# A change to a kernel

A Trainium2 kernel in Tile. Each change is traced through the code before it is run; then its result is given, and at the end why.

## The inputs

From the reference program:

~~~python
kernel_name = 'mk_decoder_preln_d2_seqx_r8_2ca469'
~~~

The reference program's inputs, by name, type and shape:

~~~text
x: float32 [8, 256, 256]
ctx_2048: float32 [8, 64, 256]
mask_BxSx4224_bf0: bool [8, 256, 528]
L0_attn_wq: float32 [256, 256]
L0_attn_bq: float32 [256]
L0_attn_wk: float32 [256, 256]
L0_attn_bk: float32 [256]
L0_attn_wv: float32 [256, 256]
L0_attn_bv: float32 [256]
L0_attn_wo: float32 [256, 256]
L0_attn_bo: float32 [256]
L0_xattn_wq: float32 [256, 256]
L0_xattn_wk: float32 [256, 256]
L0_xattn_wv: float32 [256, 256]
L0_xattn_wo: float32 [256, 256]
L0_ffn_router_weight: float32 [8, 256]
L0_ffn_w_in: float32 [8, 1024, 256]
L0_ffn_w_out: float32 [8, 256, 512]
L0_ffn_bias: float32 [256]
L1_attn_Wq: float32 [16, 256, 16]
L1_attn_bq: float32 [16, 16]
L1_attn_Wk: float32 [4, 256, 16]
L1_attn_bk: float32 [4, 16]
L1_attn_Wv: float32 [4, 256, 16]
L1_attn_bv: float32 [4, 16]
L1_xattn_Wq: float32 [256, 256]
L1_xattn_bq: float32 [256]
L1_xattn_Wkv: float32 [256, 512]
L1_xattn_bkv: float32 [512]
L1_xattn_Wp: float32 [256, 256]
L1_xattn_bp: float32 [256]
L1_ffn_w_router: float32 [256, 16]
L1_ffn_we1: float32 [16, 256, 128]
L1_ffn_we3: float32 [16, 256, 128]
L1_ffn_we2: float32 [16, 128, 256]
L1_ffn_ws1: float32 [256, 512]
L1_ffn_ws3: float32 [256, 512]
L1_ffn_ws2: float32 [512, 256]
~~~

## The kernel

This version passes the check below. Parts that the changes do not touch are left out, as marked.

~~~python
from contextlib import ExitStack
import numpy as np
import concourse.bass as bass
import concourse.tile as tile
from concourse import mybir
from concourse._compat import with_exitstack
from concourse.masks import make_causal_mask, make_identity
F32 = mybir.dt.float32
F32R = mybir.dt.float32r
BF16 = mybir.dt.bfloat16
F16 = mybir.dt.float16
U32 = mybir.dt.uint32
I32 = mybir.dt.int32
U16 = mybir.dt.uint16
U8 = mybir.dt.uint8
AF = mybir.ActivationFunctionType
ALU = mybir.AluOpType
AX = mybir.AxisListType
PSUM = bass.MemoryType.PSUM
DRAM = bass.MemoryType.DRAM
P = 128
B, S, D = 8, 256, 256
M = 64
H, HD = 16, 16
GQ = 4
G = 4
GT = B * S // G
NT = GT // P
BG = B // G
KD = D // P
E0, K0, H0 = 8, 2, 512
E1, K1, H1, HS1 = 16, 4, 128, 512
EPS = 1e-5
MASKED = -1e30
ROUND = 1.5 * 2.0**23
TWO_1024 = float(np.array([1024, 1024], np.float16).view(np.float32)[0])
LN255 = float(np.log(255.0))
LN_UP = float(np.log(16384.0))
PAIRS = ((0, 0), (0, 1), (1, 0))
VP = 3 * HD + 1
@with_exitstack
def decoder(ctx: ExitStack, tc: tile.TileContext, t: dict, out: bass.AP):
    nc = tc.nc
    const = ctx.enter_context(tc.tile_pool(name="const", bufs=1))
    raws = ctx.enter_context(tc.tile_pool(name="weights", bufs=2))
    xp = ctx.enter_context(tc.tile_pool(name="resid", bufs=1))
    shared = ctx.enter_context(tc.tile_pool(name="shared", bufs=2))
    small = ctx.enter_context(tc.tile_pool(name="small", bufs=4))
    dram_rows = ctx.enter_context(tc.tile_pool(name="rows", bufs=1, space=DRAM))
    dram = ctx.enter_context(tc.tile_pool(name="scratch", bufs=2, space=DRAM))
    split_pool = ctx.enter_context(ExitStack())
    ws = [None]
    def open_split(name, bufs):
        ws[0] = split_pool.enter_context(tc.tile_pool(name=f"split_{name}", bufs=bufs))
# ... lines 55 to 57 left out
    def open_psum(phase, name, same=(), **banks):
        of_tag.clear()
        for tag, bufs in banks.items():
            psum[tag] = phase.enter_context(
                tc.tile_pool(name=f"ps_{tag}_{name}", bufs=bufs, space=PSUM)
            )
        of_tag.update({tag: "mm" for tag in same})
    def in_psum(tag, shape, name, dtype=F32):
        tag = of_tag.get(tag, tag)
        return psum[tag].tile(shape, dtype, tag=tag, name=name)
    def bank(tag):
        return psum["sc"].tile([P, 512], F32, tag="sc", name=f"sc_{tag}")
    def turned(shape, name, dtype=F32):
        return in_psum("tp", shape, name, dtype)
    def product(shape, name):
        return in_psum("mm", shape, name)
    flip = [0]
    def evacuate(dst, src):
        flip[0] ^= 1
        if flip[0]:
            nc.vector.tensor_copy(dst, src)
        else:
            nc.scalar.copy(dst, src)
# ... lines 81 to 83 left out
    for g in range(G):
        xg = xp.tile([P, NT, D], F32, tag=f"x{g}", name=f"x{g}")
        nc.sync.dma_start(xg, x_tok[g])
        xs.append(xg)
    def load_rows(dst, src):
        n = src.shape[-1]
        view = dst.rearrange("p (k n) -> p k n", n=n)
        nc.sync.dma_start(view, src.rearrange("(k p) n -> p k n", p=P))
        return view
    def load_row(name, src):
        row = const.tile([P, src.shape[-1]], F32, tag=name, name=name)
        nc.sync.dma_start(row, src.partition_broadcast(P))
        return row
    def load_cols(name, src):
        cols = const.tile(list(src.shape), F32, tag=name, name=name)
        nc.sync.dma_start(cols, src)
        return cols
    def high(dst, src, scale=1.0, bias=None):
        if bias is not None:
            nc.scalar.activation(dst, src, AF.Identity, bias=bias, scale=float(scale))
        elif scale != 1.0:
            nc.scalar.mul(dst, src, float(scale))
        else:
            nc.scalar.copy(dst, src)
    def low(dst, src, h, scale=1.0, bias=None):
        h = h.bitcast(F32)
        if bias is not None:
            assert scale == 1.0
            nc.vector.scalar_tensor_tensor(dst, src, bias, h, ALU.add, ALU.subtract)
        elif scale != 1.0:
            nc.vector.scalar_tensor_tensor(dst, src, float(scale), h, ALU.mult, ALU.subtract)
        else:
            nc.vector.tensor_tensor(dst, src, h, ALU.subtract)
    def load_split(name, src, scale=1.0):
        n = src.shape[-1]
        raw = raws.tile([P, KD, n], F32, tag="raw", name=f"raw_{name}", bufs=2)
        nc.sync.dma_start(raw, src.rearrange("(k p) n -> p k n", p=P))
        h = ws[0].tile([P, KD, n], F32R, tag="ws", name=f"{name}_h")
        l = ws[0].tile([P, KD, n], F32R, tag="ws", name=f"{name}_l")
        high(h, raw, scale)
        low(l, raw, h, scale)
        return h, l
# ... lines 126 to 133 left out
    ident = const.tile([P, P], F32, tag="ident", name="ident")
    make_identity(nc, ident)
    causal = raws.tile([P, P], F32, tag="raw", name="causal", bufs=2)
    make_causal_mask(nc, causal, MASKED)
    ident4 = const.tile([P, 4, P], BF16, tag="ident4", name="ident4")
    nc.gpsimd.tensor_copy(ident4, ident.unsqueeze(1).to_broadcast([P, 4, P]))
    ident_bf = ident4[:, 0]
    causal4 = const.tile([P, 4, P], BF16, tag="causal4", name="causal4")
    nc.gpsimd.tensor_copy(causal4, causal.unsqueeze(1).to_broadcast([P, 4, P]))
    causal_bf = causal4[:, 0]
    ones = const.tile([P, P], BF16, tag="ones", name="ones")
    nc.vector.memset(ones, 1.0)
    earlier = const.tile([P, P], BF16, tag="earlier", name="earlier")
    nc.vector.tensor_scalar(earlier, causal, MASKED / 2, None, ALU.is_le)
    blank = const.tile([P, 2, D + 4], F32, tag="blank", name="blank")
    nc.vector.memset(blank.bitcast(I32), 1 << 20)
    nc.gpsimd.memset(blank[:, :, :D], 0.0)
    minus_half = const.tile([P, NT], F32, tag="minus_half", name="minus_half")
    nc.gpsimd.memset(minus_half, -0.5)
    pos_i = const.tile([P, S], I32, tag="pos_i", name="pos_i")
    nc.gpsimd.iota(pos_i, pattern=[[1, S]], base=0, channel_multiplier=0)
    pos = const.tile([P, S], F32, tag="pos", name="pos")
    nc.vector.tensor_copy(pos, pos_i)
    region = const.tile([P, E1], F32, tag="region", name="region")
    nc.vector.tensor_scalar(region, pos[:, :E1], float(B * S), None, ALU.mult)
    def load_context(pool, name):
        kv = pool.tile([M, B, D], F32, tag="ctx_kv", name=f"ctx_kv_{name}", bufs=1)
        nc.sync.dma_start(kv, t["ctx"].rearrange("b m d -> m b d"))
        ct = pool.tile([P, KD, B * M], F32, tag="ctx_t", name=f"ctx_t_{name}", bufs=1)
        for k in range(KD):
            tp = turned([P, B, M], f"ctx_t_{name}{k}")
            for b in range(B):
                nc.tensor.transpose(tp[:, b, :], kv[:, b, k * P : (k + 1) * P], ident[:M, :M])
            evacuate(ct[:, k, :], tp.rearrange("p b m -> p (b m)"))
        return kv, ct
    def norm_pairs(first, n_tiles, name, rows=None):
        name = f"{name}_{first}"
        g, at = divmod(first, NT)
        xg = xs[g][:, at : at + n_tiles, :]
        stats = small.tile([P, NT, 6], F32, tag="stats", name=f"stats_{name}")
        mv = small.tile([P, NT, 2], F32, tag="mv", name=f"mv_{name}")
        for n in range(n_tiles):
            nc.vector.bn_stats(stats[:, n, :], xg[:, n, :])
            nc.vector.bn_aggr(mv[:, n, :], stats[:, n, :])
        rstd = small.tile([P, NT], F32, tag="rstd", name=f"rstd_{name}")
        some = slice(0, n_tiles)
        nc.gpsimd.tensor_scalar(rstd[:, some], mv[:, some, 1], EPS, None, ALU.add)
        nc.gpsimd.tensor_tensor(rstd[:, some], rstd[:, some], minus_half[:, some], ALU.pow)
        for n in range(0, n_tiles, 2):
            if rows is None:
                xn = shared.tile([P, 2, D], F32, tag="xn", name=f"xn_{name}{n}")
            else:
                xn = rows[:, n : n + 2, :D]
            tp = turned([P, KD, 2, P], f"tpx_{name}{n}")
            for i in range(2):
                nc.vector.tensor_scalar(
                    xn[:, i, :], xg[:, n + i, :], mv[:, n + i, 0:1], rstd[:, n + i : n + i + 1],
                    ALU.subtract, ALU.mult,
                )
                for k in range(KD):
                    nc.tensor.transpose(tp[:, k, i, :], xn[:, i, k * P : (k + 1) * P], ident)
            yield n, tp.rearrange("p k i q -> p k (i q)")
    def normalised2(first, n_tiles, name, pool, bufs=2, rows=None, tag="x"):
        shape = [P, KD, n_tiles * P]
        xh = pool.tile(shape, F32R, tag=f"{tag}h", name=f"xh_{name}{first}", bufs=bufs)
        xl = pool.tile(shape, F32R, tag=f"{tag}l", name=f"xl_{name}{first}", bufs=bufs)
        for n, tp in norm_pairs(first, n_tiles, name, rows):
            cols = slice(n * P, (n + 2) * P)
            high(xh[:, :, cols], tp)
            low(xl[:, :, cols], tp, xh[:, :, cols])
        return xh, xl
    def project2(ps, lhs, rhs, lcols, rcols, ks=range(KD)):
        ks = list(ks)
        for k in ks:
            for i, (a, b) in enumerate(PAIRS):
                nc.tensor.matmul(
                    ps, lhs[a][:, k, lcols], rhs[b][:, k, rcols],
                    start=(k == ks[0] and i == 0), stop=(k == ks[-1] and i == 2),
                )
    def add_row(g, row):
        for n in range(NT):
            nc.gpsimd.tensor_tensor(xs[g][:, n, :], xs[g][:, n, :], row, ALU.add)
    def per_head(ap):
        return ap.unsqueeze(2).to_broadcast([P, H, HD])
    def tile_cols(n):
        return slice(n * P, (n + 1) * P)
    def advance(stream):
        if stream is not None:
            next(stream, None)
    def finish_stream(stream):
        if stream is not None:
            for _ in stream:
                pass
    STACKED = ((0, 0, 0, 1, 1, 2), (0, 1, 2, 0, 1, 0))
    ALIBI_ROW = 6 * HD
    SOON = 200
    RING = 3
    def stacked(st, parts, heads, b, which):
        rows = parts.rearrange("c (d h) s -> (c d) h s", h=heads)
# ... lines 233 to 243 left out
    def split_heads(work, name, g, x2, w2, bias, chunks, rows, q):
        scr = dram.tile([3, chunks * rows, GT], BF16, tag=f"scr_{q}", name=f"scr{q}_{name}{g}")
        for c in range(chunks):
            ps = product([P, GT], f"qk{q}_{name}{g}{c}")
            project2(ps[:rows], w2, x2, slice(c * rows, (c + 1) * rows), slice(None))
            three = work.tile([P, 3, GT], BF16, tag="three", name=f"three{q}_{name}{g}{c}", bufs=2)
            f = work.tile([P, GT], F32, tag="qkf", name=f"qkf{q}_{name}{g}{c}", bufs=2)
# ... lines 251 to 262 left out
    def split_values(work, name, g, x2, w2, row, heads):
        v = work.tile([P, NT, heads, VP], BF16, tag="v3", name=f"v3_{name}{g}", bufs=3)
# ... lines 265 to 267 left out
        for n in range(0, NT, per):
# ... lines 269 to 271 left out
            f = work.tile([P, per, heads, HD], F32, tag="vf", name=f"vf_{name}{g}{n}", bufs=2)
# ... lines 273 to 283 left out
    def attention(name, work, ring, top_row, ahead, kv_head, finish, each_slot=None):
        HU = 4
        NU = H // HU
        qk, values, nms, es, ets, os = {}, {}, {}, {}, {}, {}
        def prepare(g):
            x = yield from ahead(g, qk)
            values[g] = x
        def load(s):
            g, b = divmod(s, BG)
            while g not in qk:
                wanted[0] = max(wanted[0], g)
                next(every)
            scr_q, scr_k, k_heads = qk[g]
            stacked(ring[s % RING][0], scr_q, H, b, 0)
            stacked(ring[s % RING][1], scr_k, k_heads, b, 1)
        def maxima(s, c):
            tag = f"{name}{s}{c}"
            qst, kst = ring[s % RING]
            if c == 0:
                nms[s] = work.tile([P, 2, H], F32, tag="nm", name=f"nm_{tag}", bufs=3)
            nm = nms[s]
            def head(ps, h, qi, first):
                nc.tensor.matmul(
                    ps, qst[:top_row, h, qi * P : (qi + 1) * P],
                    kst[:top_row, kv_head(h), : (qi + 1) * P], start=first, stop=False,
                )
# ... lines 310 to 323 left out
        def shift(s):
            tag = f"{name}{s}"
            nm = nms.pop(s)
            parts = work.tile([P, 2, 2, H], BF16, tag="nmp", name=f"nmp_{tag}", bufs=2)
# ... lines 328 to 336 left out
            rows = work.tile([2 * H, 2, P], BF16, tag="nmr", name=f"nmr_{tag}", bufs=2)
# ... lines 338 to 341 left out
        def weights(s, c):
            tag = f"{name}{s}{c}"
            qst, kst = ring[s % RING]
            e = work.tile([P, 3, 512], F32, tag="e", name=f"e_{tag}", bufs=2)
            def head(ps, h, ki, first):
                nc.tensor.matmul(
                    ps, kst[: top_row + 2, kv_head(h), ki * P : (ki + 1) * P],
                    qst[: top_row + 2, h, ki * P :], start=first, stop=False,
                )
# ... lines 351 to 363 left out
            et = work.tile([P, 2, 3, 512], F16, tag="et", name=f"et_{tag}", bufs=3)
# ... lines 365 to 368 left out
        def outputs(s, c):
# ... lines 370 to 386 left out
            if c == 0:
                os[s] = work.tile([P, 2, H, HD], F32, tag="o", name=f"o_{tag}", bufs=2)
            a = work.tile([P, 2, HU, VP], F32, tag="avs", name=f"avs_{tag}", bufs=2)
            nc.scalar.copy(a, av)
            rz = small.tile([P, 2, HU], F32, tag="rz8", name=f"rz_{tag}")
# ... lines 392 to 399 left out
        def all_prepared():
            for g in range(G):
                while wanted[0] < g:
                    yield
                yield from prepare(g)
# ... lines 405 to 408 left out
        LAG = NU + 2
        AHEAD = 3
        def of(i):
            return units[i] if 0 <= i < len(units) else None
# ... lines 413 to 432 left out
    def turned_parts(name, o):
        flat = o.rearrange("p h d -> p (h d)")
        tp = turned([P, KD, P], f"tpo_{name}")
        for k in range(KD):
            nc.tensor.transpose(tp[:, k, :], flat[:, tile_cols(k)], ident)
        ot = [
            shared.tile([P, KD, P], F32R, tag=f"ot{i}", name=f"ot{i}_{name}") for i in range(2)
        ]
        high(ot[0], tp)
        low(ot[1], tp, ot[0])
        return ot
    T = B * S
    TS = 2 * P
    RW = D + 4
    class Moe:
        def __init__(self, name, experts, k):
            self.name, self.experts, self.k = name, experts, k
            self.steps = (T * k + experts * (TS - 1)) // TS
            spare = (self.steps - T * k // TS) * TS
            self.rows = -(-(experts * T + spare) // 512) * 512
            self.x = dram_rows.tile([self.rows, RW], F32, tag=f"x_{name}", name=f"x_{name}")
            self.y = dram_rows.tile([T * k, D], F32, tag=f"y_{name}", name=f"y_{name}")
            self.blank = []
            self.stream = self.fill()
            self.scattered = []
            self.gathered = []
        def fill(self):
            flat = self.x.rearrange("(n p r i) w -> n p r (i w)", p=P, r=2, i=2)
            src = blank.rearrange("p i w -> p (i w)").unsqueeze(1).to_broadcast([P, 2, 2 * RW])
            for n in range(self.rows // 512):
                yield nc.sync.dma_start(flat[n], src)
    def fill(m, pieces, since):
        for _ in range(pieces):
            if r := next(m.stream, None):
                after(r, [since])
    def after(instruction, others):
        for o in others:
            tc.add_manual_dep(
                instruction.ins, o.ins.name,
                mybir.DependencyInfo(mybir.DependencyClass.Sync, mybir.DependencyReason.DATA),
                reason="rows in DRAM",
            )
    def scatter(group, members, dst, rows, src, limit):
        r = nc.gpsimd.indirect_dma_start(
            out=dst, out_offset=bass.IndirectOffsetOnAxis(ap=rows, axis=0),
            in_=src, in_offset=None, bounds_check=limit - 1, oob_is_err=False,
        )
        tc.declare_no_dep(r.ins, group=group, reason="each row has one writer")
        tc.add_to_no_dep_group(group, r.ins)
        members.append(r)
        return r
    moe0, moe1 = Moe("f0", E0, K0), Moe("f1", E1, K1)
    NS = S // P
    class Router:
        def __init__(self, m, pool, weights, bufs, each=None):
            self.m, self.pool, self.weights = m, pool, weights
            self.bufs, self.each = bufs, each
            self.top = const.tile([P, T // P, 8], F32, tag="top", name=f"top_{m.name}")
            self.cum = None
            k = m.k
            self.dest = pool.tile(
                [P, T // P, k], I32, tag=f"dest_{m.name}", name=f"dest_{m.name}", bufs=1
            )
            nc.gpsimd.iota(
                self.dest, pattern=[[P * k, T // P], [-1, k]], base=k - 1, channel_multiplier=k
            )
        def sequence(self, s):
            m, pool = self.m, self.pool
            e, k, tag = m.experts, m.k, f"{m.name}_{s}"
            rows = pool.tile([P, NS, RW], F32, tag="rows", name=f"rows_{tag}", bufs=self.bufs)
            x2 = normalised2(s * NS, NS, f"r{m.name}", pool, 1, rows, "rx")
# ... lines 504 to 506 left out
            yield
            lg = in_psum("rt", [P, NS, e], f"r_{tag}")
            for n in range(NS):
                project2(lg[:, n, :], x2, self.weights, tile_cols(n), slice(None))
            logits = small.tile([P, NS, e], F32, tag=f"logits{e}", name=f"logits_{tag}")
            nc.vector.tensor_copy(logits, lg)
            yield
            index = small.tile([P, NS, 8], U32, tag="index", name=f"index_{tag}")
# ... lines 515 to 518 left out
            at = small.tile([P, NS, k], F32, tag=f"at{k}", name=f"at_{tag}")
            nc.vector.tensor_copy(at, index[:, :, :k])
            hot = pool.tile([P, NS, k, e], F32, tag="hot", name=f"hot_{tag}")
# ... lines 522 to 527 left out
            sent = pool.tile([P, NS, e], BF16, tag="sent", name=f"sent_{tag}")
            with nc.allow_low_precision("small whole numbers"):
                nc.vector.tensor_reduce(sent, hot.rearrange("p n k e -> p n e k"), AX.X, ALU.add)
            cum = pool.tile([P, NS + 1, e], BF16, tag="cum", name=f"cum_{tag}")
# ... lines 532 to 547 left out
            place = pool.tile([P, NS, e], F32, tag="place", name=f"place_{tag}")
# ... lines 549 to 554 left out
            slot = pool.tile([P, NS, k], F32, tag="slot", name=f"slot_{tag}")
            nc.vector.tensor_reduce(slot, hot, AX.X, ALU.add)
            slot_i = pool.tile([P, NS, k], I32, tag="slot_i", name=f"slot_i_{tag}")
# ... lines 558 to 565 left out
            if self.each:
                self.each(s, x2)
        def gates(self, scale):
            k, name = self.m.k, self.m.name
            shape = [P, T // P, k]
            w = const.tile(shape, F32, tag=f"w_{name}", name=f"w_{name}")
            nc.vector.tensor_tensor(
                w, self.top[:, :, :k], self.top[:, :, 0:1].to_broadcast(shape), ALU.subtract
            )
            nc.scalar.activation(w, w, AF.Exp)
            z = const.tile([P, T // P, 1], F32, tag=f"z_{name}", name=f"z_{name}")
            nc.vector.tensor_reduce(z.rearrange("p n o -> p (n o)"), w, AX.X, ALU.add)
            nc.vector.reciprocal(z, z)
            if scale != 1.0:
                nc.vector.tensor_scalar(z, z, scale, None, ALU.mult)
            nc.vector.tensor_tensor(w, w, z.to_broadcast(shape), ALU.mult)
            return w
    def steps_of(router, pool):
# ... lines 584 to 587 left out
        full = pool.tile([1, e], F32, tag="full", name=f"full_{m.name}", bufs=1)
        nc.vector.tensor_scalar(full, total[:1], TS / 2 - 0.5, 1.0 / TS, ALU.add, ALU.mult)
        nc.vector.tensor_scalar(full, full, ROUND, ROUND, ALU.add, ALU.subtract)
        until = [pool.tile([1, e], F32, tag=f"until{i}", name=f"until{i}_{m.name}", bufs=1) for i in range(2)]
# ... lines 592 to 600 left out
        past = pool.tile([1, n, e], F32, tag="past", name=f"past_{m.name}", bufs=1)
        shape = [1, n, e]
# ... lines 603 to 606 left out
        which = pool.tile([1, n], F32, tag="which", name=f"which_{m.name}", bufs=1)
        nc.vector.tensor_reduce(which, past, AX.X, ALU.add)
        nc.vector.tensor_tensor(past, past, full.unsqueeze(1).to_broadcast(shape), ALU.mult)
        first = pool.tile([1, n], F32, tag="first", name=f"first_{m.name}", bufs=1)
# ... lines 611 to 614 left out
        table = const.tile([1, 2, n], I32, tag=f"table_{m.name}", name=f"table_{m.name}")
# ... lines 616 to 619 left out
    def experts(m, pool, table, weights, chunks, deep, each_step=None):
        cols = weights.shape[-1]
        n_in = chunks * P
        for s in range(m.steps):
# ... lines 624 to 632 left out
            xr = pool.tile([P, 2, RW], F32, tag="xr", name=f"xr_{tag}", bufs=3)
# ... lines 634 to 639 left out
            to = pool.tile([P, 2], I32, tag="to", name=f"to_{tag}", bufs=6)
            nc.vector.tensor_reduce(to, xr[:, :, D:].bitcast(I32), AX.X, ALU.min)
            raw = pool.tile([P, cols], F32, tag="wraw", name=f"wraw_{tag}", bufs=deep)
            nc.sync.dma_start(raw, weights[bass.ds(which, 1)].rearrange("o p n -> (o p) n"))
            w2 = [pool.tile([P, cols], F32R, tag=f"w{i}", name=f"w{i}_{tag}", bufs=deep) for i in range(2)]
# ... lines 645 to 654 left out
            x2 = [pool.tile([P, KD, TS], F32R, tag=f"xt{i}", name=f"xt{i}_{tag}", bufs=deep) for i in range(2)]
# ... lines 656 to 658 left out
            h2 = [pool.tile([P, chunks, TS], F32R, tag=f"ht{i}", name=f"ht{i}_{tag}", bufs=deep) for i in range(2)]
            per = min(2, chunks)
            for c in range(0, chunks, per):
                pair = [psum[a].tile([P, per, TS], F32, tag=a, name=f"{a}_{tag}{c}") for a in ("ha", "hb")]
# ... lines 663 to 672 left out
            ys = pool.tile([P, 2, D], F32, tag="ys", name=f"ys_{tag}", bufs=2)
# ... lines 674 to 681 left out
    def gated2(dst, pair, pool, name):
        shape = list(pair[0].shape)
        sil = pool.tile(shape, F32, tag="sil", name=f"sil_{name}")
        nc.scalar.activation(sil, pair[0], AF.Silu)
        nc.vector.tensor_tensor(sil, sil, pair[1], ALU.mult)
        high(dst[0], sil)
        low(dst[1], sil, dst[0])
    def combine(m, pool, gates, bufs, last=None):
        for s in range(B):
            y = pool.tile([P, NS, m.k, D], F32, tag="rows", name=f"yc_{m.name}{s}", bufs=bufs)
# ... lines 692 to 696 left out
            for i in range(NS):
                g, n = divmod(s * NS + i, NT)
                for j in range(m.k):
                    nc.vector.scalar_tensor_tensor(
                        xs[g][:, n, :], y[:, i, j, :], gates[:, s * NS + i, j : j + 1], xs[g][:, n, :],
                        ALU.mult, ALU.add,
                    )
                if last:
                    last(g, n)
    def load_router(name, src, e):
        raw = const.tile([P, KD, e], F32, tag=f"{name}_raw", name=f"{name}_raw")
        nc.sync.dma_start(raw, src.rearrange("(k p) e -> p k e", p=P))
        r = [const.tile([P, KD, e], F32R, tag=f"{name}{i}", name=f"{name}{i}") for i in range(2)]
        high(r[0], raw)
        low(r[1], raw, r[0])
        return r
    r0 = load_router("r0", t["l0_router"], E0)
    r1 = load_router("r1", t["l1_router"], E1)
    shared_rows = dram_rows.tile([2, B, P, KD * S], F32, tag="shared_x", name="shared_x")
    def shared_x(s, x2):
        for i in range(2):
            nc.sync.dma_start(
                shared_rows[i, s], x2[i].rearrange("p k t -> p (k t)").bitcast(F32)
            )
    l0_bq4 = const.tile([P, KD], F32, tag="l0_bq4", name="l0_bq4")
    nc.vector.tensor_scalar(l0_bq4, l0_bq, 0.25, None, ALU.mult)
    def attention_ring(pool, k_heads, top_row):
        ring = []
        for i in range(RING):
            st = []
            for name, heads in (("qst", H), ("kst", k_heads)):
                st.append(pool.tile([P, heads, S], BF16, tag=f"{name}{i}", name=f"{name}{i}", bufs=1))
            nc.gpsimd.dma_start(st[1][top_row : top_row + 2], t["ones"][:, :k_heads])
            ring.append(st)
        return ring
    with ExitStack() as phase:
        pool = phase.enter_context(tc.tile_pool(name="a0", bufs=2))
# ... lines 734 to 738 left out
        def ahead0(g, qk):
            x2 = normalised2(g * NT, NT, "a0", pool, 1)
            add_row(g, l0_bo)
            yield
            scr_q = yield from split_heads(pool, "a0", g, x2, l0_wq, l0_bq4, KD, P, 1)
            scr_k = yield from split_heads(pool, "a0", g, x2, l0_wk, l0_bk, KD, P, 0)
            qk[g] = scr_q, scr_k, H
            return (yield from split_values(pool, "a0", g, x2, l0_wv, l0_bv, H))
        def finish0(s, qi, o):
            g, n = divmod(2 * s + qi, NT)
            ps = product([P, D], f"wo0_{s}{qi}")
            project2(ps, turned_parts(f"a0{s}{qi}", o), l0_wo, slice(None), slice(None))
            nc.vector.tensor_tensor(xs[g][:, n, :], ps, xs[g][:, n, :], ALU.add)
# ... lines 752 to 757 left out
    ctx_parts = [dram_rows.tile([D, B * M], F32, tag=f"ctx{i}", name=f"ctx_part{i}") for i in range(2)]
    with ExitStack() as phase:
        keep = phase.enter_context(tc.tile_pool(name="x0_keep", bufs=1))
        open_psum(phase, "x0", sc=3, tp=2, mm=2, rt=1)
        SK = S + M
        ctx_th, ctx_tl = (
            keep.tile([P, KD, B * M], F32R, tag=f"ctx_t{i}", name=f"ctx_t{i}") for i in "hl"
        )
        ctx_kvs = [keep.tile([M, B, D], F32R, tag=f"ctx_kv{i}", name=f"ctx_kv{i}") for i in range(2)]
        with tc.tile_pool(name="x0_first", bufs=1) as pool:
# ... lines 768 to 774 left out
        pool = phase.enter_context(tc.tile_pool(name="x0", bufs=2))
        router0 = Router(moe0, pool, r0, 2)
        def two_parts(shape, tag, name):
            return [pool.tile(shape, F32R, tag=f"{tag}{i}", name=f"{name}_{i}") for i in range(2)]
        def split2(dst, src, at):
            high(at(dst[0]), src)
            low(at(dst[1]), src, at(dst[0]))
# ... lines 782 to 809 left out
        def first(s):
# ... lines 811 to 813 left out
            nm = small.tile([P, 2], F32, tag="nm", name=f"nm_{tag}")
            e = pool.tile([P, 2, SK], F32, tag="ex", name=f"e_{tag}")
            z = small.tile([P, 2], F32, tag="z", name=f"z_{tag}")
# ... lines 817 to 830 left out
            rz = small.tile([P, 2], F32, tag="rz2", name=f"rz_{tag}")
# ... lines 832 to 872 left out
        def all_prepared():
            for g in range(G):
                ready[g] = yield from ahead_x0(g)
        STEPS = 9
        every = all_prepared()
        for _ in range(STEPS + 1):
# ... lines 879 to 898 left out
    with ExitStack() as phase:
        pool = phase.enter_context(tc.tile_pool(name="f0", bufs=2))
        open_psum(phase, "f0", tp=2, mm=2, ha=2, hb=2)
        bias0 = load_row("bias0", t["l0_ffn_bias"])
        def each_step(s, at):
            fill(moe1, 2, at)
            if s < T // P:
                g, n = divmod(s, NT)
                after(nc.gpsimd.tensor_tensor(xs[g][:, n], xs[g][:, n], bias0, ALU.add), [at])
# ... lines 908 to 918 left out
    NM = B * M // P
    HALF = H // 2
    TH = 4
    x1_stack = ctx.enter_context(ExitStack())
    keep = x1_stack.enter_context(tc.tile_pool(name="x1_keep", bufs=1))
    asks = x1_stack.enter_context(tc.tile_pool(name="x1_queries", bufs=2))
    y_wq = load_split("y_wq", t["l1x_wq"], 0.25)
    y_wk = load_split("y_wk", t["l1x_wkv"][:, :D])
    y_wv = load_split("y_wv", t["l1x_wkv"][:, D:])
    y_bk = load_row("y_bk", t["l1x_bkv"][:D])
    y_bv = load_cols("y_bv", t["l1x_bv"])
    y_bq = load_row("y_bq", t["l1x_bq"])
    y_bp = load_row("y_bp", t["l1x_bp"])
    nc.vector.tensor_scalar(y_bq, y_bq, 0.25, None, ALU.mult)
    vy = keep.tile([P, NM, H, 2, HD], BF16, tag="vy", name="vy")
    off = keep.tile([P, P], F32R, tag="off", name="off")
    vsum = keep.tile([P, H * 2 * HD], F32R, tag="vsum", name="vsum")
    y_wp = [ws[0].tile([P, KD, D], F32R, tag="ws", name=f"y_wp{i}") for i in range(2)]
    scr_k = dram_rows.tile([2 * D, B * M], F32, tag="scr_k", name="scr_k")
    scr_q = {}
    def scale_and_inverse(amax, shape, name):
        s = small.tile(shape, F32, tag="qs", name=f"qs_{name}")
        nc.vector.tensor_scalar(s, amax, 1.0 / 127.0, 1e-8, ALU.mult, ALU.max)
        rs = small.tile(shape, F32, tag="qrs", name=f"qrs_{name}")
        nc.vector.reciprocal(rs, s)
        return s, rs
    def quantised_rows(scr, cols, name, ps_of, bias, sign=1.0):
        y = asks.tile([P, D], F32, tag="y", name=f"y_{name}")
        nc.vector.tensor_tensor(y, ps_of(), bias, ALU.add)
        yh = y.rearrange("p (h d) -> p h d", d=HD)
        amax = small.tile([P, H], F32, tag="amax", name=f"amax_{name}")
        nc.vector.tensor_reduce(amax, yh, AX.X, ALU.max, apply_absolute_value=True)
        s, rs = scale_and_inverse(amax, [P, H], name)
        yield
        nc.gpsimd.tensor_tensor(yh, yh, per_head(rs), ALU.mult)
        nc.vector.tensor_scalar(y, y, ROUND, ROUND, ALU.add, ALU.subtract)
        nc.gpsimd.tensor_tensor(yh, yh, per_head(s), ALU.mult)
        yield
        tp = turned([P, KD, P], f"tpy_{name}")
        for k in range(KD):
            nc.tensor.transpose(tp[:, k, :], y[:, tile_cols(k)], ident)
        two = asks.tile([P, 2, KD, P], F32R, tag="xtwo", name=f"two_{name}")
        high(two[:, 0], tp, sign)
        low(two[:, 1], tp, two[:, 0], sign)
        nc.sync.dma_start(
            scr[:, cols].rearrange("(m p) t -> p m t", p=P),
            two.rearrange("p c k t -> p (c k) t").bitcast(F32),
        )
        yield
    def load_stack(dst, scr, parts):
        for c, part in enumerate(parts):
            nc.sync.dma_start(
                dst[c * HD : (c + 1) * HD].bitcast(F32),
                scr[part * D : (part + 1) * D].rearrange("(h d) t -> d h t", d=HD),
            )
    def contexts(pool):
        ctx2 = [pool.tile([P, KD, B * M], F32R, tag=f"ctx{i}", name=f"x1ctx{i}") for i in range(2)]
        for i in range(2):
            nc.sync.dma_start(ctx2[i].bitcast(F32), ctx_parts[i].rearrange("(k p) t -> p k t", p=P))
        for n in range(NM):
            def keys(n=n):
                ps = product([P, D], f"ky{n}")
                project2(ps, ctx2, y_wk, tile_cols(n), slice(None))
                return ps
            yield from quantised_rows(scr_k, tile_cols(n), f"k{n}", keys, y_bk, -1.0)
        wp_raw = raws.tile([P, KD, D], F32, tag="raw", name="raw_wp", bufs=2)
        nc.sync.dma_start(wp_raw, t["l1x_wp"].rearrange("(k p) n -> p k n", p=P))
        for c in range(KD):
            ps = product([P, B * M], f"vy{c}")
            project2(ps, y_wv, ctx2, tile_cols(c), slice(None))
            yv = pool.tile([P, B * M], F32, tag="yv", name=f"yv{c}")
            nc.scalar.activation(yv, ps, AF.Identity, bias=y_bv[:, c : c + 1])
            amax = small.tile([P, 1], F32, tag="amaxv", name=f"amaxv{c}")
# ... lines 992 to 997 left out
            upper = pool.tile([P, B * M], F32, tag="upper", name=f"upper{c}")
            nc.vector.tensor_scalar(upper, yv, 1.0 / 16, ROUND, ALU.mult, ALU.add)
            parts = pool.tile([P, 2, B * M], BF16, tag="vparts", name=f"vparts{c}")
# ... lines 1001 to 1015 left out
        ps = product([P, H * 2 * HD], "vsum")
# ... lines 1017 to 1025 left out
    def queries():
        for s in range(B):
            while attended[0] <= s:
                yield
            x2 = normalised2(s * NS, NS, "x1", asks, 1)
            for i in range(NS):
                g, n = divmod(s * NS + i, NT)
                nc.gpsimd.tensor_tensor(xs[g][:, n], xs[g][:, n], y_bp, ALU.add)
            yield
            for i in range(NS):
                tn = s * NS + i
                def ps_of(i=i, tn=tn):
                    ps = product([P, D], f"q_{tn}")
                    project2(ps, x2, y_wq, tile_cols(i), slice(None))
                    return ps
                scr_q[tn] = dram.tile([2 * D, P], F32, tag="scr_xq", name=f"scr_xq{tn}", bufs=16)
                yield from quantised_rows(scr_q[tn], slice(None), f"q{tn}", ps_of, y_bq)
                asked[0] = tn + 1
    asking = queries()
    with ExitStack() as phase:
        pool = phase.enter_context(tc.tile_pool(name="a1", bufs=2))
        open_psum(phase, "a1", sc=4, tp=2, mm=2)
        ring = attention_ring(pool, GQ, ALIBI_ROW)
        def ahead1(g, qk):
            x2 = normalised2(g * NT, NT, "a1", pool, 1)
            yield
            scr_q = yield from split_heads(pool, "a1", g, x2, l1_wq, l1_bq, KD, P, 1)
            scr_k = yield from split_heads(pool, "a1", g, x2, l1_wk, l1_bk, 1, GQ * HD, 0)
            qk[g] = scr_q, scr_k, GQ
            return (yield from split_values(pool, "a1", g, x2, l1_wv, l1_bv, GQ))
        first = phase.enter_context(tc.tile_pool(name="x1_first", bufs=1))
        preparing = contexts(first)
        def each_slot(at):
            advance(preparing)
            if asked[0] < 2 * NS:
                advance(asking)
        def finish1(s, qi, o):
            g, n = divmod(2 * s + qi, NT)
            nc.gpsimd.tensor_tensor(
                xs[g][:, n, :], xs[g][:, n, :], o.rearrange("p h d -> p (h d)"), ALU.add
            )
            if qi:
                attended[0] = s + 1
# ... lines 1069 to 1072 left out
    with ExitStack() as phase:
        pool = phase.enter_context(tc.tile_pool(name="x1", bufs=2))
        open_psum(phase, "x1", same=("tp", "rt"), sc=5, mm=2, av=1)
        kst = pool.tile([P, H, B * M], F32R, tag="xkst", name="xkst", bufs=1)
# ... lines 1077 to 1081 left out
        for i in range(2):
            tl = pool.tile([P, H, P], F32R, tag=f"xqst{i}", name=f"xqst{i}", bufs=1)
# ... lines 1084 to 1087 left out
        for i in range(4):
            tl = pool.tile([P, TH, B * M], F16, tag=f"e16{i}", name=f"e16{i}", bufs=1)
# ... lines 1090 to 1093 left out
        def load_queries(tn):
            while asked[0] <= tn:
                next(asking)
            load_stack(qsts[tn % 2], scr_q.pop(tn), (0, 0, 1))
        n_heads = G * NT * H
        LAG = 14
        e_of, t_of, z_of, av_of, later = {}, {}, {}, {}, []
        def weights_of(hi):
# ... lines 1102 to 1106 left out
            sc = psum["sc"].tile([P, B * M], F32, tag="sc", name=f"sc_x1{hi}")
# ... lines 1108 to 1110 left out
            if j == 0:
                e_of[chunk] = steps16[chunk % 4]
                if h == 0:
                    z_of[tn] = small.tile([P, H], F32, tag="zx", name=f"z_x1{tn}")
            nm = small.tile([P, 1], F32, tag="nmx", name=f"nm_x1{hi}", bufs=8)
            unused = pool.tile([P, B * M], BF16, tag="unused", name=f"unused_x1{hi}", bufs=3)
# ... lines 1117 to 1121 left out
            if j == TH - 1:
                t_of[chunk] = pool.tile([P, TH * NM, P], F16, tag="eT", name=f"eT{chunk}", bufs=4)
# ... lines 1124 to 1126 left out
        def product_of(hi):
            tn, h = divmod(hi, H)
            chunk, j = divmod(hi, TH)
            if h == 0:
                av_of[tn] = psum["av"].tile([P, H, 2, HD], F32, tag="av", name=f"av_x1{tn}")
# ... lines 1132 to 1142 left out
        def finish1(tn):
            rz = small.tile([P, H], F32, tag="rz", name=f"rz_x1{tn}")
            nc.vector.reciprocal(rz, z_of.pop(tn))
            a = pool.tile([P, H, 2, HD], F32, tag="avx", name=f"a_x1{tn}")
            nc.scalar.copy(a, av_of.pop(tn))
            o = pool.tile([P, H, HD], F32, tag="o", name=f"o_x1{tn}")
            nc.gpsimd.tensor_tensor(o, a[:, :, 0], a[:, :, 1], ALU.add)
            nc.gpsimd.tensor_tensor(o, o, per_head(rz), ALU.mult)
            done[tn] = o
        def finish2(tn):
            done[tn] = turned_parts(f"x1{tn}", done[tn])
        def finish3(tn):
            g, n = divmod(tn, NT)
            ps = product([P, D], f"wp_x1{tn}")
            project2(ps, done.pop(tn), y_wp, slice(None), slice(None))
            nc.vector.tensor_tensor(xs[g][:, n, :], ps, xs[g][:, n, :], ALU.add)
            s, last = divmod(tn, NS)
            if last:
                routes.append(router1.sequence(s))
# ... lines 1162 to 1180 left out
    with ExitStack() as phase:
        pool = phase.enter_context(tc.tile_pool(name="f1", bufs=2))
        open_psum(phase, "f1", tp=2, mm=1, ha=2, hb=2, rt=1)
        shared_w = []
        for name, src in (("ws1", t["l1_ws1"]), ("ws3", t["l1_ws3"]), ("ws2", t["l1_ws2"])):
            n = src.shape[-1]
            k = src.shape[0] // P
            raw = pool.tile([P, k, n], F32, tag="wsraw", name=f"raw_{name}", bufs=1)
            nc.sync.dma_start(raw, src.rearrange("(k p) n -> p k n", p=P))
            two = [
                pool.tile([P, k, n], F32R, tag=f"{name}{i}", name=f"{name}{i}", bufs=1)
                for i in range(2)
            ]
            high(two[0], raw)
            low(two[1], raw, two[0])
            shared_w.append(two)
        ws1, ws3, ws2 = shared_w
        def shared_expert(s):
            x2 = [pool.tile([P, KD, S], F32R, tag=f"sx{i}", name=f"sx{i}_{s}") for i in range(2)]
            for i in range(2):
                nc.sync.dma_start(
                    x2[i].rearrange("p k t -> p (k t)").bitcast(F32), shared_rows[i, s]
                )
            h2 = [
                pool.tile([P, HS1 // P, S], F32R, tag=f"sh{i}", name=f"sh{i}_{s}", bufs=2)
                for i in range(2)
            ]
            per = 2
            for c in range(0, HS1 // P, per):
                pair = [
                    psum[a].tile([P, per, S], F32, tag=a, name=f"{a}_s1{s}{c}") for a in ("ha", "hb")
                ]
                for a, w in enumerate((ws1, ws3)):
                    for i in range(per):
                        project2(pair[a][:, i], w, x2, tile_cols(c + i), slice(None))
                gated2([a[:, c : c + per] for a in h2], pair, pool, f"s1{s}{c}")
            for i in range(NS):
                g, n = divmod(s * NS + i, NT)
                y = product([P, D], f"ys_s1{g}{n}")
                project2(y, h2, ws2, tile_cols(i), slice(None), range(HS1 // P))
                nc.vector.scalar_tensor_tensor(
                    xs[g][:, n, :], y, 1.0 / (K1 + 1.0), xs[g][:, n, :], ALU.mult, ALU.add
                )
# ... lines 1224 to 1226 left out
        def each_step(s, at):
            if s % 8 == 7 and s // 8 < 5:
                shared_expert(2 + s // 8)
# ... lines 1230 to 1235 left out
def _by_dim(w):
    return w.reshape(w.shape[0], -1, HD).transpose(0, 2, 1).reshape(w.shape[0], -1)
def _cols(v):
    return v.reshape(-1, P).T
def _packed(*weights):
    return np.concatenate(
        [
            w.reshape(w.shape[0], -1, P, w.shape[2]).transpose(0, 2, 1, 3).reshape(w.shape[0], P, -1)
            for w in weights
        ],
        2,
    )
def _alibi():
    start = 2.0 ** (-8.0 / H)
    left = np.array([start * start**h for h in range(H)], np.float32)
    ones, place = np.ones((H, S), np.float32), np.tile(np.arange(S, dtype=np.float32), (H, 1))
    slope = []
    for _ in range(3):
        whole, exponent = np.frexp(left)
        slope.append(np.ldexp(np.round(whole * 2.0**8), exponent - 8).astype(np.float32))
        left = left - slope[-1]
    slope = [s[:, None] * ones for s in slope]
    return np.stack([np.stack([*slope, *[place] * 3]), np.stack([*[place] * 3, *[-s for s in slope]])])
def _laid_out(i):
    def heads(w):
        return w.transpose(1, 0, 2).reshape(D, -1)
# ... lines 1262 to 1304 left out
def kernel(**inputs):
# ... lines 1306 to 1309 left out
    for name, a in _laid_out({k: np.asarray(v) for k, v in inputs.items()}).items():
        arrays[f"in_{name}"] = np.ascontiguousarray(a)
        args[name] = nc.dram_tensor(
            f"in_{name}", a.shape, mybir.dt.from_np(a.dtype), kind="ExternalInput"
        ).ap()
    out = nc.dram_tensor("out", (B, S, D), F32, kind="ExternalOutput").ap()
# ... lines 1316 to 1320 left out
~~~

## The check

Each version is built for the chip and then run in the instruction-level simulator with its race detector on. The run must end, and the outputs must be finite and agree with the reference within bounds. A version can fail by a data race, a semaphore race, a deadlock, NaN or inf, wrong values, a read of memory that it has not written, or a refusal by the build. The simulator fills memory that was never written with NaN and refuses most reads of bytes that still belong to an earlier tile. Tile gives a tile its slot at its first write; tiles of one tag take their slots in the order in which the code first writes them, while other ready work may be reordered; a deadlock over slots is found when the kernel is built. The race detector takes semaphore waits and drains, with what follows from them, as order. Queue order serves between TensorE's matmuls and transposes, except in the row-tile case below; on another engine it does not order a compute instruction's write after an earlier compute instruction's read, whatever the distance. It also counts as data races, when nothing orders them, two engines on one PSUM bank and 32-partition quadrant, reads included; two matmuls from different row tiles of one tiling mode into one bank and quadrant; and two Pool instructions in which different Q7 cores both read or both write the same 16 partitions, the cores being counted from each operand's start partition. A wait on an engine's compute instruction covers its earlier compute instructions. Most reads of SBUF or PSUM bytes last written under another tensor's name are refused, padding included.

## Change 1, to the kernel above

~~~diff
--- before.py
+++ after.py
@@ -143,6 +143,8 @@
     causal_bf = causal4[:, 0]
     ones = const.tile([P, P], BF16, tag="ones", name="ones")
     nc.vector.memset(ones, 1.0)
+    one_row = const.tile([1, P], F32R, tag="one_row", name="one_row")
+    nc.vector.memset(one_row.bitcast(F32), 1.0)
     earlier = const.tile([P, P], BF16, tag="earlier", name="earlier")
     nc.vector.tensor_scalar(earlier, causal, MASKED / 2, None, ALU.is_le)
     blank = const.tile([P, 2, D + 4], F32, tag="blank", name="blank")
@@ -166,7 +168,7 @@
                 nc.tensor.transpose(tp[:, b, :], kv[:, b, k * P : (k + 1) * P], ident[:M, :M])
             evacuate(ct[:, k, :], tp.rearrange("p b m -> p (b m)"))
         return kv, ct
-    def norm_pairs(first, n_tiles, name, rows=None):
+    def norm_pairs(first, n_tiles, name, rows=None, on_pool=False):
         name = f"{name}_{first}"
         g, at = divmod(first, NT)
         xg = xs[g][:, at : at + n_tiles, :]
@@ -179,6 +181,10 @@
         some = slice(0, n_tiles)
         nc.gpsimd.tensor_scalar(rstd[:, some], mv[:, some, 1], EPS, None, ALU.add)
         nc.gpsimd.tensor_tensor(rstd[:, some], rstd[:, some], minus_half[:, some], ALU.pow)
+        if on_pool:
+            shift = small.tile([P, NT], F32, tag="nshift", name=f"nshift_{name}")
+            nc.gpsimd.tensor_tensor(shift[:, some], mv[:, some, 0], rstd[:, some], ALU.mult)
+            nc.gpsimd.tensor_scalar(shift[:, some], shift[:, some], -1.0, None, ALU.mult)
         for n in range(0, n_tiles, 2):
             if rows is None:
                 xn = shared.tile([P, 2, D], F32, tag="xn", name=f"xn_{name}{n}")
@@ -186,29 +192,39 @@
                 xn = rows[:, n : n + 2, :D]
             tp = turned([P, KD, 2, P], f"tpx_{name}{n}")
             for i in range(2):
-                nc.vector.tensor_scalar(
-                    xn[:, i, :], xg[:, n + i, :], mv[:, n + i, 0:1], rstd[:, n + i : n + i + 1],
-                    ALU.subtract, ALU.mult,
-                )
+                col = slice(n + i, n + i + 1)
+                if on_pool:
+                    nc.gpsimd.tensor_scalar(
+                        xn[:, i, :], xg[:, n + i, :], rstd[:, col], shift[:, col],
+                        ALU.mult, ALU.add,
+                    )
+                else:
+                    nc.vector.tensor_scalar(
+                        xn[:, i, :], xg[:, n + i, :], mv[:, col, 0], rstd[:, col],
+                        ALU.subtract, ALU.mult,
+                    )
                 for k in range(KD):
                     nc.tensor.transpose(tp[:, k, i, :], xn[:, i, k * P : (k + 1) * P], ident)
             yield n, tp.rearrange("p k i q -> p k (i q)")
-    def normalised2(first, n_tiles, name, pool, bufs=2, rows=None, tag="x"):
+    def normalised2(first, n_tiles, name, pool, bufs=2, on_pool=False):
         shape = [P, KD, n_tiles * P]
-        xh = pool.tile(shape, F32R, tag=f"{tag}h", name=f"xh_{name}{first}", bufs=bufs)
-        xl = pool.tile(shape, F32R, tag=f"{tag}l", name=f"xl_{name}{first}", bufs=bufs)
-        for n, tp in norm_pairs(first, n_tiles, name, rows):
+        xh = pool.tile(shape, F32R, tag="xh", name=f"xh_{name}{first}", bufs=bufs)
+        xl = pool.tile(shape, F32R, tag="xl", name=f"xl_{name}{first}", bufs=bufs)
+        for n, tp in norm_pairs(first, n_tiles, name, None, on_pool):
             cols = slice(n * P, (n + 2) * P)
             high(xh[:, :, cols], tp)
             low(xl[:, :, cols], tp, xh[:, :, cols])
         return xh, xl
-    def project2(ps, lhs, rhs, lcols, rcols, ks=range(KD)):
+    def project2(ps, lhs, rhs, lcols, rcols, ks=range(KD), row=None):
         ks = list(ks)
+        for i in range(2 if row else 0):
+            nc.tensor.matmul(ps, one_row, row[i], start=(i == 0), stop=False)
         for k in ks:
             for i, (a, b) in enumerate(PAIRS):
                 nc.tensor.matmul(
                     ps, lhs[a][:, k, lcols], rhs[b][:, k, rcols],
-                    start=(k == ks[0] and i == 0), stop=(k == ks[-1] and i == 2),
+                    start=(not row and k == ks[0] and i == 0),
+                    stop=(k == ks[-1] and i == 2),
                 )
     def add_row(g, row):
         for n in range(NT):
@@ -500,14 +516,20 @@
             m, pool = self.m, self.pool
             e, k, tag = m.experts, m.k, f"{m.name}_{s}"
             rows = pool.tile([P, NS, RW], F32, tag="rows", name=f"rows_{tag}", bufs=self.bufs)
-            x2 = normalised2(s * NS, NS, f"r{m.name}", pool, 1, rows, "rx")
+            xt = pool.tile([P, KD, S], F32, tag="rxt", name=f"rxt_{tag}", bufs=1)
+            for _, tp in norm_pairs(s * NS, NS, f"r{m.name}", rows, True):
+                nc.scalar.copy(xt, tp)
             nc.gpsimd.tensor_copy(
                 rows[:, :, D : D + k].bitcast(I32), self.dest[:, s * NS : (s + 1) * NS]
             )
             yield
             lg = in_psum("rt", [P, NS, e], f"r_{tag}")
             for n in range(NS):
-                project2(lg[:, n, :], x2, self.weights, tile_cols(n), slice(None))
+                for c in range(KD):
+                    nc.tensor.matmul(
+                        lg[:, n, :], xt[:, c, tile_cols(n)], self.weights[:, c, :],
+                        start=(c == 0), stop=(c == KD - 1),
+                    )
             logits = small.tile([P, NS, e], F32, tag=f"logits{e}", name=f"logits_{tag}")
             nc.vector.tensor_copy(logits, lg)
             yield
@@ -564,7 +586,7 @@
                     )
                     yield
             if self.each:
-                self.each(s, x2)
+                self.each(s, xt)
         def gates(self, scale):
             k, name = self.m.k, self.m.name
             shape = [P, T // P, k]
@@ -704,20 +726,14 @@
                 if last:
                     last(g, n)
     def load_router(name, src, e):
-        raw = const.tile([P, KD, e], F32, tag=f"{name}_raw", name=f"{name}_raw")
-        nc.sync.dma_start(raw, src.rearrange("(k p) e -> p k e", p=P))
-        r = [const.tile([P, KD, e], F32R, tag=f"{name}{i}", name=f"{name}{i}") for i in range(2)]
-        high(r[0], raw)
-        low(r[1], raw, r[0])
+        r = const.tile([P, KD, e], F32, tag=name, name=name)
+        nc.sync.dma_start(r, src.rearrange("(k p) e -> p k e", p=P))
         return r
     r0 = load_router("r0", t["l0_router"], E0)
     r1 = load_router("r1", t["l1_router"], E1)
-    shared_rows = dram_rows.tile([2, B, P, KD * S], F32, tag="shared_x", name="shared_x")
-    def shared_x(s, x2):
-        for i in range(2):
-            nc.sync.dma_start(
-                shared_rows[i, s], x2[i].rearrange("p k t -> p (k t)").bitcast(F32)
-            )
+    shared_rows = dram_rows.tile([B, P, KD * S], F32, tag="shared_x", name="shared_x")
+    def shared_x(s, xt):
+        nc.sync.dma_start(shared_rows[s], xt.rearrange("p k t -> p (k t)"))
     l0_bq4 = const.tile([P, KD], F32, tag="l0_bq4", name="l0_bq4")
     nc.vector.tensor_scalar(l0_bq4, l0_bq, 0.25, None, ALU.mult)
     def attention_ring(pool, k_heads, top_row):
@@ -925,11 +941,17 @@
     y_wq = load_split("y_wq", t["l1x_wq"], 0.25)
     y_wk = load_split("y_wk", t["l1x_wkv"][:, :D])
     y_wv = load_split("y_wv", t["l1x_wkv"][:, D:])
-    y_bk = load_row("y_bk", t["l1x_bkv"][:D])
+    def load_row2(name, src, scale=1.0):
+        raw = keep.tile([1, D], F32, tag=f"{name}_raw", name=f"{name}_raw")
+        nc.sync.dma_start(raw, src.unsqueeze(0))
+        two = [keep.tile([1, D], F32R, tag=f"{name}{i}", name=f"{name}{i}") for i in range(2)]
+        high(two[0], raw, scale)
+        low(two[1], raw, two[0], scale)
+        return two
+    y_bk = load_row2("y_bk", t["l1x_bkv"][:D])
     y_bv = load_cols("y_bv", t["l1x_bv"])
-    y_bq = load_row("y_bq", t["l1x_bq"])
+    y_bq = load_row2("y_bq", t["l1x_bq"], 0.25)
     y_bp = load_row("y_bp", t["l1x_bp"])
-    nc.vector.tensor_scalar(y_bq, y_bq, 0.25, None, ALU.mult)
     vy = keep.tile([P, NM, H, 2, HD], BF16, tag="vy", name="vy")
     off = keep.tile([P, P], F32R, tag="off", name="off")
     vsum = keep.tile([P, H * 2 * HD], F32R, tag="vsum", name="vsum")
@@ -942,9 +964,9 @@
         rs = small.tile(shape, F32, tag="qrs", name=f"qrs_{name}")
         nc.vector.reciprocal(rs, s)
         return s, rs
-    def quantised_rows(scr, cols, name, ps_of, bias, sign=1.0):
+    def quantised_rows(scr, cols, name, ps_of, sign=1.0):
         y = asks.tile([P, D], F32, tag="y", name=f"y_{name}")
-        nc.vector.tensor_tensor(y, ps_of(), bias, ALU.add)
+        nc.scalar.copy(y, ps_of())
         yh = y.rearrange("p (h d) -> p h d", d=HD)
         amax = small.tile([P, H], F32, tag="amax", name=f"amax_{name}")
         nc.vector.tensor_reduce(amax, yh, AX.X, ALU.max, apply_absolute_value=True)
@@ -978,9 +1000,9 @@
         for n in range(NM):
             def keys(n=n):
                 ps = product([P, D], f"ky{n}")
-                project2(ps, ctx2, y_wk, tile_cols(n), slice(None))
+                project2(ps, ctx2, y_wk, tile_cols(n), slice(None), row=y_bk)
                 return ps
-            yield from quantised_rows(scr_k, tile_cols(n), f"k{n}", keys, y_bk, -1.0)
+            yield from quantised_rows(scr_k, tile_cols(n), f"k{n}", keys, -1.0)
         wp_raw = raws.tile([P, KD, D], F32, tag="raw", name="raw_wp", bufs=2)
         nc.sync.dma_start(wp_raw, t["l1x_wp"].rearrange("(k p) n -> p k n", p=P))
         for c in range(KD):
@@ -1027,7 +1049,7 @@
         for s in range(B):
             while attended[0] <= s:
                 yield
-            x2 = normalised2(s * NS, NS, "x1", asks, 1)
+            x2 = normalised2(s * NS, NS, "x1", asks, 1, True)
             for i in range(NS):
                 g, n = divmod(s * NS + i, NT)
                 nc.gpsimd.tensor_tensor(xs[g][:, n], xs[g][:, n], y_bp, ALU.add)
@@ -1036,10 +1058,10 @@
                 tn = s * NS + i
                 def ps_of(i=i, tn=tn):
                     ps = product([P, D], f"q_{tn}")
-                    project2(ps, x2, y_wq, tile_cols(i), slice(None))
+                    project2(ps, x2, y_wq, tile_cols(i), slice(None), row=y_bq)
                     return ps
                 scr_q[tn] = dram.tile([2 * D, P], F32, tag="scr_xq", name=f"scr_xq{tn}", bufs=16)
-                yield from quantised_rows(scr_q[tn], slice(None), f"q{tn}", ps_of, y_bq)
+                yield from quantised_rows(scr_q[tn], slice(None), f"q{tn}", ps_of)
                 asked[0] = tn + 1
     asking = queries()
     with ExitStack() as phase:
@@ -1197,10 +1219,10 @@
         ws1, ws3, ws2 = shared_w
         def shared_expert(s):
             x2 = [pool.tile([P, KD, S], F32R, tag=f"sx{i}", name=f"sx{i}_{s}") for i in range(2)]
-            for i in range(2):
-                nc.sync.dma_start(
-                    x2[i].rearrange("p k t -> p (k t)").bitcast(F32), shared_rows[i, s]
-                )
+            xt = pool.tile([P, KD, S], F32, tag="sxt", name=f"sxt_{s}")
+            nc.sync.dma_start(xt.rearrange("p k t -> p (k t)"), shared_rows[s])
+            high(x2[0], xt)
+            low(x2[1], xt, x2[0])
             h2 = [
                 pool.tile([P, HS1 // P, S], F32R, tag=f"sh{i}", name=f"sh{i}_{s}", bufs=2)
                 for i in range(2)
~~~

### Trace

1. Hunks in order.
- `one_row`: a [1, 128] F32R tile in `const`, written by a VectorE memset through an F32 bitcast.
- `norm_pairs`: gains `on_pool`, a `nshift` tile [P, 4] in `small` (4 slots), and a GpSimd form of the normalising step.
- `normalised2`: loses `rows` and `tag`, gains `on_pool`.
- `project2`: gains `row`, two matmuls with one contraction row ahead of the group.
- `Router.sequence`: `rxt`, one F32 tile, replaces the `rxh`/`rxl` pair; the logits become F32 matmuls; `self.each` gets `xt`.
- `load_router`: one F32 tile instead of a raw and two parts.
- `shared_rows`: loses its leading axis of 2; `shared_x` does one DMA.
- `load_row2`: six [1, 256] tiles in `keep`; `y_bk` and `y_bq` leave `const`.
- `quantised_rows`: a ScalarE copy instead of the VectorE add of a bias; calls adjusted.
- `queries`: `on_pool` is True.
- `shared_expert`: loads `sxt` and splits it there.

2. `one_row`: is it written before it is read, and under its own name? `nc.vector.memset(one_row.bitcast(F32), 1.0)` fills all 128 words of partition 0, and the matmul reads exactly [1, 128]. The bitcast keeps the tile, as `dst[...].bitcast(F32)` does in `load_stack`, whose F32R result also feeds matmuls. 1.0 is exact in any rounding. Tile places the VectorE-to-TensorE wait.

3. `norm_pairs` with `on_pool`, NS = 2 tiles: `some` is 0:2, `shift` = mean × rstd over columns 0 and 1, then × −1 in place. For i = 0, `col` is 0:1; for i = 1, 1:2. The result is x·rstd − mean·rstd, which equals (x − mean)·rstd. Each scalar operand is [P, 1], F32 and written beforehand.
Operands are legal for GpSimd, as `xg`, `rstd`, `shift` and `xn` are all in SBUF. Could Pool instructions collide across Q7 cores? All operands start at partition 0 and span 128, so core k meets only its own 16 partitions; Tile adds the waits for in-place `shift`. In the non-Pool branch, `mv[:, col, 0]` is still [P, 1].

4. Do the four `nshift` slots cause a cycle? The last reader is the second normalising instruction of the same call, and every printed caller drains the generator without yielding outward in between. Allocation therefore follows use in code order; no cycle.

5. `normalised2` signature: printed callers in `ahead0` and `ahead1` pass five positional arguments, still first, n_tiles, name, pool, bufs. `queries` passes `True` sixth, which is now `on_pool`. The router no longer calls it. The caller in `ahead_x0` is left out and is not guessed at.

6. `project2` with `row`: y_bk is a Python list of two tiles, so `2 if row else 0` gives 2. First trip: `matmul(ps, one_row, row[0], start=True)`, lhsT [1, 128], rhs [1, 256], output [128, 256], 1 KiB in one bank. Second: `row[1]`, start False. Then k = 0, i = 0 has `start=(not row and ...)`, which is False, so it accumulates; the last, k = 1 and i = 2, has stop True. One start opens the group and covers all 256 columns and four quadrants, so every bit is set before the accumulating writes. Without `row`, `not row` is True and the old flags return.

7. Can the one-row matmul race with the 128-row ones in the same bank? Both start at array row 0. Per the Trainium skill's TensorE page, the row tile follows the operand's start partition; the hazard named in the check is different row tiles of one tiling mode. A small tile at row 0 lies within the rows of the full one and is not a second tile of the same mode; the matmuls complete in program order. The later read waits on the last matmul, which covers its predecessors. Closed by that ordering, with a little doubt about how the mode of K = 1 is taken.

8. Values of the bias: `load_row2` puts scale·raw, rounded, in `two[0]` and scale·raw − h in `two[1]`. For y_bq, scale 0.25 matches the removed multiply, and for y_bk it is 1.0. Ones times each part, summed in fp32, restores the bias. The DMA source `src.unsqueeze(0)` is [1, 256], equal to the raw tile. All six tiles have separate tags with one slot each, live in `keep`, and are written before `contexts` or `queries` runs.

9. `nc.scalar.copy(y, ps_of())`: ScalarE reads PSUM and writes SBUF, legal, shapes [128, 256] both. The removed VectorE add was the only printed reader of the bias here. `amax` on VectorE follows by a tracked dependency.

10. Router: the loop over `norm_pairs` runs once, n = 0, and `tp` is [P, 2, 256], the shape of `xt`. So the whole-tile copy fills `xt` and no later trip overwrites it. Logits: for n = 0, c = 0 starts and c = 1 stops; then n = 1 starts in the same bank. Its start clears bits, not data, and the n = 0 group is already finished, so its sums stay. Both operands are F32, K = 128, output [128, e]. Precision is not below the split pair's, so top-k choices should hold.

11. Does `rxt` with bufs=1 lock up? Its readers are the matmuls and `self.each` at the end of `sequence`; the replaced `rxh`/`rxl` also had one slot and the same final reader. The write of the next sequence sits at the same place, so the order of releases is unaltered. `rows` columns D onward are still written by the same `tensor_copy`; the scatter is left out.

12. `shared_rows[s]` is [128, 512] and `xt` flattened is [128, 512]. `shared_expert` reads the same shape under the same tensor. Then `high(x2[0], xt)` and `low(x2[1], xt, x2[0])` fill both F32R parts before the matmuls. The construction of `router1` with its callback is left out.

13. Space: `keep` grows 6 KiB, `const` loses 2 KiB of broadcast rows and some router bytes and gains 512 B, so a1 grows roughly 4.2 KiB. In x1 the router gives back 2 KiB; f1 gains 4 KiB for `sxt` less the `const` saving. a1 carries the ring (30 KiB), `e`, `et`, the split weights and the context tiles, and is well filled. The total cannot be formed, since `open_split` sizes and several tiles are left out. This stays the main open risk.

14. Weighing: no fault appears in the printed lines. The riskiest new access is the one-row matmul opening a bank that full-height matmuls then add to; `start=(i == 0)` together with program order from array row 0 closes it. The residual doubts are the fit of a1 and the builder's treatment of F32R with one row. The forecast is that the version passes.

Verdict before the run: it passes the check (chance of passing: 75 in 100).

### Result

The version passed the check.

## Why change 1 passed

A near version read memory that it had not written, or went out of bounds:

~~~text
OOBError: RegAP byte_offset=19169280 out of bounds for memref x_f0_148 with byte size max_offset=19169280
~~~

From that version to this one:

~~~diff
--- before.py
+++ after.py
@@ -526,8 +526,8 @@
             lg = in_psum("rt", [P, NS, e], f"r_{tag}")
             for n in range(NS):
-                for k in range(KD):
+                for c in range(KD):
                     nc.tensor.matmul(
-                        lg[:, n, :], xt[:, k, tile_cols(n)], self.weights[:, k, :],
-                        start=(k == 0), stop=(k == KD - 1),
+                        lg[:, n, :], xt[:, c, tile_cols(n)], self.weights[:, c, :],
+                        start=(c == 0), stop=(c == KD - 1),
                     )
             logits = small.tile([P, NS, e], F32, tag=f"logits{e}", name=f"logits_{tag}")
~~~

The easiest place to break was the name of the loop variable in `sequence`. The method binds `e, k, tag = m.experts, m.k, ...` and, after the logits, uses `k` in `at`, `index[:, :, :k]`, `hot` and `slot`. The passing loop is `for c in range(KD)`, so `k` stays 2 for f0 and 4 for f1.

The near version's `for k in range(KD)` leaves `k` at KD − 1 = 1. `Moe` still sizes with its own k = 2: steps = (4096 + 2040) // 256 = 23, spare = (23 − 16) · 256 = 1792, rows = 18176 rounded up to 18432. At 260 words of 4 bytes that is 19169280 bytes, exactly the message's limit for `x_f0`; the refused offset is row 18432, the first past the end.

The likely path, since `steps_of` and `experts` are partly left out: one choice per token gives 2048 rows rather than 4096, so full steps may number as few as 8, not 16. More than 7 idle steps then run on past row 16384, and the ninth starts at 16384 + 8 · 256 = 18432.

The deciding rule is Python's function scope, from the code; the bound comes from the message. The one-row matmuls open their group with `start=(i == 0)` and the simulator accepted them.

On a chip. No chip run of this version is shown, and a pass in the simulator leaves that open.

The trace in hindsight. The forecast was right, but step 10, which ran the router's loop, checked the flags and shapes and never asked whether `c` or `k` was used afterwards; that was where a near version broke. The counts recompute: 6 KiB more in `keep`, 2 KiB less in `const`, 30 KiB of ring, about 4.2 KiB net in a1. The result settles the fit left open in step 13 and, for build and simulator, the one-row F32R matmul of step 7. Steps 5, 12 and 13 touched left-out lines and said so.

To carry over. When a change puts a new Python loop into a method that has already bound short names, check that the loop variable does not rebind one read later, here `k`, and compare any count derived from it with the buffer sized by the original.
